# A change to a kernel

A Trainium2 kernel in raw Bass. Each change is traced through the code before it is run; then its result is given, and at the end why.

## The inputs

From the reference program:

~~~python
kernel_name = 'mk_conv_preact_d2_conv_nchw64_r2_6f18e0'
~~~

The reference program's inputs, by name, type and shape:

~~~text
x: float32 [8, 32, 80, 80]
L0_conv_w_off: float32 [18, 32, 3, 3]
L0_conv_b_off: float32 [18]
L0_conv_w_dcn: float32 [32, 32, 3, 3]
L0_conv_b_dcn: float32 [32]
L0_conv_gamma: float32 [32]
L0_conv_beta: float32 [32]
L0_conv_run_mean: float32 [32]
L0_conv_run_var: float32 [32]
L1_conv_w_om1: float32 [27, 32, 3, 3]
L1_conv_b_om1: float32 [27]
L1_conv_w_dcn1: float32 [32, 32, 3, 3]
L1_conv_bn1_g: float32 [32]
L1_conv_bn1_b: float32 [32]
L1_conv_bn1_m: float32 [32]
L1_conv_bn1_v: float32 [32]
L1_conv_w_om2: float32 [27, 32, 3, 3]
L1_conv_b_om2: float32 [27]
L1_conv_w_dcn2: float32 [32, 32, 3, 3]
L1_conv_bn2_g: float32 [32]
L1_conv_bn2_b: float32 [32]
L1_conv_bn2_m: float32 [32]
L1_conv_bn2_v: float32 [32]
~~~

## The kernel

This version passes the check below. Parts that the changes do not touch are left out, as marked.

~~~python
import numpy as np
import concourse.bass as bass
from concourse import mybir
from contextlib import ExitStack
from collections import namedtuple
B, C, H, W = 8, 32, 80, 80
HALVES, IMG = 2, 4
PAIRS = 4
P = IMG * C
R2 = 2 * C
TAPS, GROUPS, TPG = 9, 3, 3
PW = W + 2
LEAD = PW + 2
# ... lines 14 to 20 left out
TR, TC = 16, 8
# ... lines 22 to 24 left out
UNITS = 4
IDXS = UNITS * TAPS
XL = 26 * 256
DENSE = 26
SH = 5
RUN = SH * C
EDGE = 200
WENT = ENTRIES + EDGE
NTB = 3
GBUF = 3
# ... lines 35 to 40 left out
STRIPS, SROWS, SCOLS, SFIRST = 12, 4, 64, 16
WY = 10
TAPW = WY * C
MARGIN, LOWEST, HIGHEST = 3.5, -14, 6
MIXED_C = "xdxdfd" + "xdxfd" * 3, "xdxdfd" + "xdxdf"
WBUILD = range(0, 5), range(5, 9)
# ... lines 47 to 52 stand in the diff
NPAR = 13
# ... lines 54 to 58 left out
REST = tuple(t for t in ALL if t // NT in (0, 4) or t % NT == 4)
# ... lines 60 to 62 left out
def build_program(nc, x, w_off, b_off, w_dcn, par, ident_d, base_y_d, base_x_d, bbase_d, out):
# ... lines 64 to 70 stand in the diff
    ctx = ExitStack()
    with ctx:
# ... lines 73 to 76 left out
        def sem(name):
            return ctx.enter_context(nc.semaphore(name))
        X = sb("X", [P, HALVES, XL])
        PADS = [sb(f"PAD{i}", [P, PADLEN]) for i in range(3)]
        PAD = [p[:, LEAD:] for p in PADS]
# ... lines 82 to 88 left out
        MASK = sb("MASK", [128, UNITS, TAPS])
# ... lines 90 to 96 left out
        GT_C2 = SIDE3[:, 0:2 * IDXS].rearrange("p (n two) -> p n two", two=2)
# ... lines 98 to 103 stand in the diff
        BASE_Y = sb("BASE_Y", [128, NT * TAPS])
        BASE_X = sb("BASE_X", [128, 2 * NT * TAPS])
        BBASE = sb("BBASE", [128, IDXS])
        ARENA = sb("ARENA", [128, 8060])
# ... lines 108 to 117 left out
        def spare(at, n, rows_=128):
            return PADS[1][0:rows_, 5120 + at:5120 + at + n]
        def lent(h, at, n, rows_=128):
            return X[0:rows_, h, at:at + n]
        def lender(p):
            return 1 if p == 0 else 0
# ... lines 124 to 133 stand in the diff
            return [lent(lender(p), 4992, WY1 * TPG * C), arena(5468, WY1 * TPG * C)]
        PRODS1 = {p: [t.rearrange("p (w c) -> p w c", w=WY1) for t in products1(p)] for p in C1_ROWS}
        class Lent:
            def __init__(self, h):
                self.smax = lent(h, 6528, IDXS)
# ... lines 139 to 145 stand in the diff
        XT = PADS[1][0:W, 0:5120]
        PRODS = [t.rearrange("p (w c) -> p w c", w=WY) for t in (arena(4608, 960), arena(5568, 960), spare(0, 960))]
        TY = [t.rearrange("p (n w) -> p n w", w=WY) for t in (arena(6528, 360), spare(960, 360))]
        OFFX = spare(1320, 256).rearrange("p (s n) -> p s n", s=2)
        MASKS = arena(6888, 36).rearrange("p (b k) -> p b k", b=UNITS)
# ... lines 151 to 157 left out
        PXP = spare(1576, 256, 1)
        IOTA = sb("IOTA", [128, WY])[:, :]
        BOFFX = sb("BOFFX", [128, 1])
# ... lines 161 to 164 left out
        BOFF = [sb(f"BOFF{s}", [128, 1]) for s in (L0, C1, C2)]
        WDCN = sb("WDCN", [TPG * C, 3, GROUPS, C])
# ... lines 167 to 175 left out
        BTP = [ps(f"BTP{i}", [128, 512]) for i in range(2)]
        OFF = ps("OFF", [128, 512])
        OFFC, OFFT = OFF[:, 0:256], OFF[:, 256:512]
        WPS = ps("WPS", [128, 512])
        WEIGHTS = [WPS[:, i * IDXS * CORNERS:(i + 1) * IDXS * CORNERS].rearrange("p (n s) -> p n s", s=CORNERS) for i in range(GBUF)]
# ... lines 181 to 187 stand in the diff
        x_first = [sem(f"x_first{c}") for c in range(CHUNKS)]
# ... lines 189 to 206 left out
        prod_used = sem("prod_used")
# ... lines 208 to 228 left out
        const1_ready = sem("const1_ready")
# ... lines 230 to 233 left out
        xo1_stored = sem("xo1_stored")
        tx1_loaded = [sem(f"tx1_loaded{i}") for i in range(2)]
# ... lines 236 to 241 stand in the diff
        pe_go = sem("pe_go")
# ... lines 243 to 247 left out
                self.off_tr = sem(p + "off_tr")
# ... lines 249 to 256 left out
                self.samp_ready = sem(p + "samp_ready")
                self.projected = sem(p + "projected")
                self.out_read = sem(p + "out_read")
# ... lines 260 to 262 left out
        main = Pipe("")
# ... lines 264 to 301 left out
        def strip_row(seg, t):
            return (C1_ROWS[seg.p][0] if seg.kind == "c" else SFIRST) + SROWS * t
        def half_out(seg, t):
            at = LEAD + (strip_row(seg, t // 2) + t % 2 * 2 + 1) * PW + 1
            return PADS[seg.dst][rows(seg.p), at:at + 2 * PW].rearrange("p (r c) -> p r c", c=PW)[:, :, 0:SCOLS]
# ... lines 307 to 315 left out
        def strip4(ap):
            return ap.rearrange("p (r c) -> p r c", c=SCOLS)
# ... lines 318 to 327 left out
        def out_slot(seg, po):
            return OUT[0][:, po * 256:(po + 1) * 256] if seg.z is main else OUT[po][:, 0:256]
        def out_tile(seg, po):
            return out_slot(seg, po)[rows(seg.p), :]
# ... lines 332 to 358 left out
        def mix(on, c, kinds, gseg, at, dseg, at_d, cseg, at_c, then=""):
# ... lines 360 to 427 left out
        def schedule(eng, on):
# ... lines 429 to 442 left out
            for p in C1_ROWS:
# ... lines 444 to 450 left out
                if p < PAIRS - 1:
                    mix(on, c, MIXED_C[0], g, 0, DSEG[p + 1], 0, s, 0)
                    if p == 0:
                        builds_of(on, c, WBUILD[1], KB["w", 1], DSEG[2], True)
                    mix(on, c, MIXED_C[1], g, 12, DSEG[p + 1], 17, s, 4, "f")
                    if p == 2:
                        on.dense_done(c.u)
                    on.norm(3 + p, (p + 1) // 2, (p + 1) % 2, None, c.u)
                    mix(on, c, "f", g, 18, None, 0, s, 6, "f")
                    builds_of(on, c, WBUILD[0], KB["t", p + 1], GSEG[p + 1], False)
                    mix(on, c, "f", g, 19, None, 0, s, 7)
# ... lines 462 to 464 left out
                    mix(on, c, "g", g, 20, None, 0, s, 8)
                    if p == 0:
                        on.spill()
                else:
                    on.finished(ENDS[0])
                    for k, kinds in enumerate(("gf", "ff", "ff")):
                        mix(on, c, kinds, g, 2 * k, None, 0, s, max(0, 2 * k - 1), "f")
                        builds_of(on, c, range(3 * k, 3 * k + 3), KB["t", PAIRS], GSEG[PAIRS], False)
# ... lines 473 to 528 left out
        def turned(seg, t):
            m_out = 2 * NO[seg.s]
            each = 64 if paired(seg, t) else m_out
            return OFFT[:, 0:2 * each].rearrange("p (tt r) -> p tt r", tt=2)[:, :, 0:m_out].rearrange("p tt (im o) -> p tt im o", im=2)
# ... lines 533 to 584 left out
        def _(sp):
# ... lines 586 to 653 left out
            def load_strip(si, tt):
                sp.wait_ge(xo_stored, 64 * (si + 1))
                if si:
# ... lines 657 to 669 stand in the diff
                def lend():
# ... lines 671 to 686 left out
                def dense_done(u):
                    sp.wait_ge(c2_zeroed, 1)
                    load_offset_weights(C2, c2_loaded)
# ... lines 690 to 706 left out
                def prepare(seg, t, q, n, md):
# ... lines 708 to 712 left out
                    if seg.kind in "cs":
                        sp.wait_ge(main.off_evac, n + 1)
                        for tt in range(2):
# ... lines 716 to 722 stand in the diff
# ... lines 723 to 807 left out
        def _(pe):
            class on:
# ... lines 810 to 852 left out
                def columns1(p, built, halves):
# ... lines 854 to 857 left out
                    if halves:
                        pe.wait_ge(weighted1, 18 * halves)
                    start = [column_evacs(p - 1, half) for half in range(2)]
# ... lines 861 to 868 stand in the diff
# ... lines 869 to 886 left out
                def turn_offsets(seg, t, q, n, md):
                    m_out = 2 * NO[seg.s]
# ... lines 889 to 896 stand in the diff
                        last = nc.tensor.transpose(OFFT[:, tt * m_out:(tt + 1) * m_out], OFFS[0:m_out, tt, :], IDENT[0:m_out, 0:m_out])
                    last.then_inc(seg.z.off_tr, 1)
# ... lines 899 to 911 left out
                def convolve_halves(seg, t, q, n, md):
                    z, s = seg.z, seg.s
# ... lines 914 to 920 stand in the diff
                    for k in range(TAPS):
                        for tt in range(2):
# ... lines 923 to 930 stand in the diff
                            else:
                                out_ = out_.rearrange("p (r c) -> p r c", c=TC)
# ... lines 933 to 1022 left out
                def consume_pair(step, dense):
                    for b in range(UNITS):
# ... lines 1025 to 1033 left out
                            on.convolve_after_tile(*dense.prep, step.prep)
# ... lines 1035 to 1116 stand in the diff
                    pe.wait_ge(main.out_read, U_C2 + 2)
                    pe.wait_ge(weighted1, 18 * HALF)
# ... lines 1119 to 1239 left out
        def _(act):
            class on:
# ... lines 1242 to 1251 left out
                def build_step(kb, i, seg, windows, strips=0, pairs=0, halves=0, upto=None):
# ... lines 1253 to 1257 left out
                    nc.scalar.activation(to, block_, ACT.Copy).then_inc(tb_evac[0], 1)
                def finished(u, z=main):
                    pass
# ... lines 1261 to 1271 stand in the diff
                    if halves:
                        act.wait_ge(taps1, 18 * halves)
                    start = sum(len(column_groups(j)[1]) for j in C1_ROWS if j < p)
                    r0, groups = column_groups(p)
# ... lines 1276 to 1287 stand in the diff
                    on.take_offsets(*prep)
# ... lines 1289 to 1327 left out
                def sample(projected, x):
                    act.wait_ge(main.projected, projected)
                    nc.scalar.activation(SAMP[:, x], RED[x][0:TPG * C, 0:GROUPS * 128].rearrange("p (g n) -> p g n", g=GROUPS),
                                         ACT.Copy).then_inc(main.samp_ready, 1)
                def samples_unit(z, v, x):
                    act.wait_ge(z.projected, v + 1)
                    nc.scalar.activation(SAMP[:, x], RED[x][0:TPG * C, 0:GROUPS * 128].rearrange("p (g n) -> p g n", g=GROUPS),
                                         ACT.Copy).then_inc(z.samp_ready, 1)
                def finish(step, projected=None):
                    seg, t, u, po = step.seg, step.t, step.u, step.po
# ... lines 1338 to 1344 stand in the diff
                                             bias=SHF[ps_, s:s + 1], scale=SCL[ps_, s:s + 1]).then_inc(z.out_read, 1)
                    else:
                        act.wait_ge(z.tile_done, u + 1)
                        nc.scalar.activation(T1[ps_, po], out_tile(seg, po), ACT.Relu,
                                             bias=SHF[ps_, s:s + 1], scale=SCL[ps_, s:s + 1]).then_inc(z.out_read, 1)
# ... lines 1350 to 1417 left out
                def dense_done(u):
                    pass
# ... lines 1420 to 1452 left out
                def consume_pair(step, dense):
# ... lines 1454 to 1468 left out
                    if step.ahead:
                        for im in range(2):
                            on.tents1(*step.ahead, im)
# ... lines 1472 to 1497 stand in the diff
                        on.tents1(*step.ahead, 1)
# ... lines 1499 to 1508 left out
        def _(dve):
# ... lines 1510 to 1520 left out
            class on:
# ... lines 1522 to 1569 left out
                def constants1(to, lends):
                    nc.vector.memset(to.one, 1.0)
# ... lines 1572 to 1588 stand in the diff
                            last = nc.vector.scalar_tensor_tensor(out=to.column[:, o:o + 13:6], in0=second.to_broadcast([2, 3]), scalar=c - 1.0,
# ... lines 1590 to 1606 left out
                def columns1(p, built, halves):
# ... lines 1608 to 1612 left out
                    r0, groups = column_groups(p)
# ... lines 1614 to 1620 stand in the diff
                        dve.wait_ge(prep_v, n0 + k)
                    ty, lent_ = TY1[seg.p], LENT[seg.p]
# ... lines 1623 to 1628 stand in the diff
                    nc.vector.tensor_tensor(out=lent_.smax, in0=lent_.smax, in1=FLAT[:, :], op=ALU.max).then_inc(range1_ready, 1)
                    nc.vector.scalar_tensor_tensor(out=lent_.sneg, in0=FLAT[:, :], scalar=-1.0, in1=lent_.sneg, op0=ALU.mult, op1=ALU.max).then_inc(range1_ready, 1)
# ... lines 1631 to 1840 left out
                def scale(z, m, q, b):
                    dve.wait_ge(z.gathered[b], 16 * TAPS * (m + 1))
                    slots = G[:, b].rearrange("p k (s c) -> p (k s) c", s=CORNERS)
                    nc.vector.tensor_tensor(out=slots, in0=slots,
                                            in1=WEIGHTS[q][:, b * TAPS:(b + 1) * TAPS, :].rearrange("p k s -> p (k s)").unsqueeze(2).to_broadcast([128, TAPS * CORNERS, C]),
                                            op=ALU.mult).then_inc(z.scaled, 1)
# ... lines 1847 to 1851 left out
                def part(m, b):
                    g = G[:, b]
                    dve.wait_ge(main.scaled, UNITS * m + b + 1)
                    dve.wait_ge(main.reduced, UNITS * m + b + 1)
                    nc.vector.tensor_tensor(out=PARTS[b % 2][:, :, :, :], in0=g[:, :, 0:2 * C].rearrange("p k (s c) -> p s k c", s=2),
                                            in1=g[:, :, 2 * C:].rearrange("p k (s c) -> p s k c", s=2), op=ALU.add).then_inc(main.summed, 1)
# ... lines 1858 to 1912 left out
                def dense_done(u):
                    dve.wait_ge(main.tile_done, u + 2)
                    nc.vector.memset(WOFF[C2][:, :, :], 0.0).then_inc(c2_zeroed, 1)
                def consume(step):
# ... lines 1917 to 1931 left out
                    if step.prep:
# ... lines 1933 to 1972 stand in the diff
# ... lines 1973 to 1977 left out
                def finish(seg, t, u, po):
                    z, ps_ = seg.z, rows(seg.p)
                    dve.wait_ge(z.out_read, u + 1 + 2)
                    if seg.s == C1:
                        dve.sem_inc(z.tile_done, 1)
                    elif seg.kind == "s":
                        x = x_strip(seg, t)
                        nc.vector.tensor_tensor(out=x, in0=x, in1=strip4(T1[ps_, po]), op=ALU.add).then_inc(z.tile_done, 1)
                    elif seg.kind == "d":
                        x = x_flat(seg, t)
                        nc.vector.tensor_tensor(out=x, in0=x, in1=T1[ps_, po], op=ALU.add).then_inc(z.tile_done, 1)
                        for c in range(16):
                            if last_tile(c) == t - 1:
                                dve.wait_ge(z.tile_done, u + 2)
                                step(nc.vector.bn_stats(out=STATS[ps_, c, :], in_=x_rows(ps_, seg.p // 2, 5 * c, 5 * c + 5)))
                    else:
                        x = x_tile(seg, t)
                        nc.vector.tensor_tensor(out=x, in0=x, in1=flat4(T1[ps_, po]), op=ALU.add).then_inc(z.tile_done, 1)
                def consume_pair(step, dense):
# ... lines 1997 to 2015 left out
                    if step.closes:
                        for now in (step, dense):
                            on.finish(now.seg, now.t, now.u, now.po)
                def weight_window(step, b, gr):
                    dve.wait_ge(prod_used, step.wg + (GROUPS if step.drain and b == 0 else 3 * b + gr + 1))
                    corner = WIN[b // 2][:, b % 2, gr, 0:C]
                    win = bass.AP(corner.tensor, corner.offset, [list(corner.ap[0]), [C, TPG], [RUN, 3], [1, 3 * C]])
                    first = b % 2 * TAPS + TPG * gr
                    w9 = W9[step.q][b // 2][:, first:first + TPG, :].rearrange("p j s -> p (j s)")
                    nc.vector.tensor_tensor(out=PROD[gr].rearrange("p (dy dx) (j c) -> p j dy dx c", dy=3, j=TPG), in0=win.rearrange("p j dy (dx c) -> p j dy dx c", dx=3), in1=w9.rearrange("p (j dy dx) -> p j dy dx", j=TPG, dy=3).unsqueeze(4).to_broadcast([128, TPG, 3, 3, C]), op=ALU.mult).then_inc(prod, 1)
# ... lines 2026 to 2091 left out
        return nc.dram_tensor(name, v.shape, f32, kind="ExternalInput").ap()
# ... lines 2093 to 2113 left out
~~~

## The check

Each version is built for the chip and then run in the instruction-level simulator with its race detector on. The run must end, and the outputs must be finite and agree with the reference within bounds. A version can fail by a data race, a semaphore race, a deadlock, NaN or inf, wrong values, a read of memory that it has not written, or a refusal by the build. The simulator fills memory that was never written with NaN and refuses most reads of bytes that still belong to an earlier tile. The race detector takes semaphore waits and drains, with what follows from them, as order. Queue order serves between TensorE's matmuls and transposes, except in the row-tile case below; on another engine it does not order a compute instruction's write after an earlier compute instruction's read, whatever the distance. It also counts as data races, when nothing orders them, two engines on one PSUM bank and 32-partition quadrant, reads included; two matmuls from different row tiles of one tiling mode into one bank and quadrant; and two Pool instructions in which different Q7 cores both read or both write the same 16 partitions, the cores being counted from each operand's start partition. A wait on an engine's compute instruction covers its earlier compute instructions. Most reads of SBUF or PSUM bytes last written under another tensor's name are refused, padding included.

## Change 1, to the kernel above

~~~diff
--- before.py
+++ after.py
@@ -47,6 +47,8 @@
 C1_ROWS = {0: (32, 48), 1: (32, 48), 2: (32, 48), 3: (32, 64)}
 WY1, BELOW1 = 15, 6
 TAPW1 = WY1 * C
+XW, XSTEP = 64, W - 64
+TX_TAPS = (0, 5), (5, TAPS)
 L0, C1, C2 = 0, 1, 2
 NO = {L0: 18, C1: 27, C2: 27}
 (P_BDCN, P_GAMMA, P_BETA, P_MEAN, P_VAR, P_G1, P_B1, P_M1, P_V1, P_G2, P_B2, P_M2, P_V2) = range(13)
@@ -64,7 +66,7 @@
     f32, i32, u32 = mybir.dt.float32, mybir.dt.int32, mybir.dt.uint32
     ALU, ACT = mybir.AluOpType, mybir.ActivationFunctionType
     xo = [nc.dram_tensor(f"xo{i}", (2, 2, TAPS, 128), f32, kind="Internal") for i in range(2)]
-    xo1 = [nc.dram_tensor(f"xo1_{i}", (2, 2, TAPS, 128), f32, kind="Internal") for i in range(2)]
+    xo1 = [nc.dram_tensor(f"xo1_{i}", (2, 2, TAPS, 2, 64), f32, kind="Internal") for i in range(2)]
     x1 = nc.dram_tensor("x1", (P, H * PW), f32, kind="Internal").ap()
     wtabs = [nc.dram_tensor(f"wtab{h}", (2 * WENT, R2), f32, kind="Internal") for h in range(HALVES)]
     tables = [nc.dram_tensor(f"table{g}", (2 * ENTRIES, R2), f32, kind="Internal").ap() for g in range(2 * PAIRS)]
@@ -98,6 +100,7 @@
         FLAT = sb("FLAT", [128, IDXS])
         OFFS = sb("OFFS", [128, 2, 128])
         SAMP = sb("SAMP", [TPG * C, 2, GROUPS, 128])
+        SAMP_HALF = SAMP[:, 1, 0:2, :]
         T1 = sb("T1", [P, 2, 256])
         TB = [sb(f"TB{i}", [128, 2, BT * R2]) for i in range(NTB)]
         IDENT = sb("IDENT", [128, 128])
@@ -124,10 +127,10 @@
         def lent_at(p):
             first, end = C1_ROWS[p]
             return 2 * C * (end - first + WY1 + 1)
-        XT1 = {p: lent(lender(p), 0, lent_at(p), W).rearrange("p (b y c) -> p b y c", b=2, c=C) for p in C1_ROWS}
-        TX1F = {p: [lent(lender(p), lent_at(p) + 1152 * i, 1152, W) for i in range(2)] for p in C1_ROWS}
-        TX1 = {p: [t.rearrange("p (k n) -> p k n", k=TAPS) for t in TX1F[p]] for p in C1_ROWS}
-        TY1 = {p: lent(lender(p), lent_at(p) + 2304, IDXS * WY1).rearrange("p (n w) -> p n w", w=WY1) for p in C1_ROWS}
+        XT1 = {p: lent(lender(p), 0, lent_at(p)).rearrange("p (b y c) -> p b y c", b=2, c=C) for p in C1_ROWS}
+        TX1F = {p: [lent(lender(p), lent_at(p) + 128 * k0, 128 * (k1 - k0)) for k0, k1 in TX_TAPS] for p in C1_ROWS}
+        TX1 = {p: lent(lender(p), lent_at(p), 128 * TAPS).rearrange("p (k b n) -> p k b n", k=TAPS, b=2) for p in C1_ROWS}
+        TY1 = {p: lent(lender(p), lent_at(p) + 1152, IDXS * WY1).rearrange("p (n w) -> p n w", w=WY1) for p in C1_ROWS}
         def products1(p):
             if p == PAIRS - 1:
                 return [arena(2268 + i * WY1 * TPG * C, WY1 * TPG * C) for i in range(2)]
@@ -139,7 +142,7 @@
                 self.sneg = lent(h, 6564, IDXS)
                 const = lent(h, 6600, 3 + WY1)
                 self.below_row = const[:, 2 + WY1:3 + WY1]
-                self.negp, self.one, self.iota = const[0:W, 0:1], const[0:W, 1:2], const[:, 2:2 + WY1]
+                self.negp, self.one, self.iota = const[:, 0:1], const[:, 1:2], const[:, 2:2 + WY1]
                 self.column = X[96:98, h, 0:256]
                 self.steps = X[96:98, h, 256:256 + SCOLS]
         LENT = {p: Lent(lender(p)) for p in C1_ROWS}
@@ -181,7 +184,6 @@
         RED = [ps(f"RED{i}", [128, 512]) for i in range(2)]
         OUT = [ps(f"OUT{i}", [128, 512]) for i in range(2)]
         TAP = BTP + [OUT[1]]
-        TAPS1 = {p: TAP if p == PAIRS - 1 else BTP for p in C1_ROWS}
         def weights9(bank, at, taps):
             return bank[:, at:at + 9 * taps].rearrange("p (n s) -> p n s", s=9)
         W9 = [[weights9(OUT[1], 0, 18), weights9(OUT[1], 162, 18)], [weights9(OUT[1], 324, 18), weights9(WPS, 288, 18)]]
@@ -236,6 +238,7 @@
         tx1_abs = sem("tx1_abs")
         tx1_ready = sem("tx1_ready")
         taps1 = sem("taps1")
+        group_sampled = sem("group_sampled")
         weighted1 = sem("weighted1")
         xt1_psum = sem("xt1_psum")
         xt1_evac = [sem("xt1_evac_s"), sem("xt1_evac_v")]
@@ -657,13 +660,14 @@
                     sp.wait_ge(taps, 36 * (si - 1) + 18 * (tt + 1))
                 src = bass.AP(xo[si % 2], tt * 2 * TAPS * 128, [[0, W], [1, 2 * TAPS * 128]])
                 sp.dma_start(TXF[tt], src).then_inc(tx_loaded[tt], 16)
-            def load_half(seg, t, im):
-                h = seg.first + t
+            def load_half(seg, t, i):
+                h, (k0, k1) = seg.first + t, TX_TAPS[i]
                 sp.wait_ge(xo1_stored, 64 * (h // 2 + 1))
                 if h:
-                    sp.wait_ge(taps1, 18 * (h - 1) + 9 * (im + 1))
-                src = bass.AP(xo1[h // 2 % 2], (t % 2 * 2 + im) * TAPS * 128, [[0, W], [1, TAPS * 128]])
-                sp.dma_start(TX1F[seg.p][im], src).then_inc(tx1_loaded[im], 16)
+                    sp.wait_ge(taps1, 18 * (h - 1) + 2 * k1)
+                for side in range(2):
+                    src = bass.AP(xo1[h // 2 % 2], ((t % 2 * 2 + side) * TAPS + k0) * 128, [[0, XW], [1, (k1 - k0) * 128]])
+                    sp.dma_start(TX1F[seg.p][i][XW * side:XW * side + XW, :], src).then_inc(tx1_loaded[i], 16)
             class on:
                 def norm(k, h, half, src, u=None):
                     pass
@@ -716,7 +720,8 @@
                             for b in range(2):
                                 first = 64 * tt + b * each + 1
                                 if seg.kind == "c":
-                                    sp.dma_start(xo1[md % 2].ap()[tt, b], OFFS[first:first + 2 * TAPS:2, 1, :]).then_inc(xo1_stored, 16)
+                                    sp.dma_start(xo1[md % 2].ap()[tt, :, :, b].rearrange("h k n -> k h n"),
+                                                 OFFS[first:first + 2 * TAPS:2, 1, :].rearrange("k (h n) -> k h n", h=2)).then_inc(xo1_stored, 16)
                                 else:
                                     sp.dma_start(xo[q].ap()[tt, b], OFFX[first:first + 2 * TAPS:2, 0, :]).then_inc(xo_stored, 16)
                     if seg.kind == "c" and t == 0:
@@ -861,8 +866,10 @@
                     for j, (row, count) in enumerate(groups):
                         pe.wait_ge(xt1_evac[j % 2], start[j % 2] + j // 2)
                         for r in range(count):
-                            at = LEAD + (row + r + 1) * PW + 1
-                            last = nc.tensor.transpose(BTP[j % 2][0:W, r * R2:(r + 1) * R2], PADS[src][ps_, at:at + W], IDENT[ps_, ps_])
+                            for side in range(2):
+                                at = LEAD + (row + r + 1) * PW + 1 + XSTEP * side
+                                last = nc.tensor.matmul(BTP[j % 2][XW * side:XW * side + XW, r * R2:(r + 1) * R2], PADS[src][ps_, at:at + XW],
+                                                        IDENT[ps_, ps_], start=True, stop=True)
                         last.then_inc(xt1_psum, 1)
                 def prepare(*prep):
                     on.convolve(*prep)
@@ -889,8 +896,16 @@
                     pe.wait_ge(seg.z.off_evac, n + 1)
                     pe.sem_inc(pe_go, 1)
                     if paired(seg, t):
-                        offs = OFFX[:, 0, :] if seg.kind == "s" else OFFS[:, int(seg.kind == "c"), :]
                         np_ = 64 + m_out
+                        if seg.kind == "c":
+                            for side in range(2):
+                                for im in range(2):
+                                    out_ = OFFT[64 * im:64 * im + 64, 0:128].rearrange("p (tt r) -> p tt r", tt=2)[:, :, side * 27:(side + 1) * 27]
+                                    pick = IDENT[0:np_, 0:128].rearrange("p (tt r) -> p tt r", tt=2)[:, :, im * 27:(im + 1) * 27]
+                                    last = nc.tensor.matmul(out_, OFFS[0:np_, 1, 64 * side:64 * side + 64], pick, start=True, stop=True)
+                            last.then_inc(seg.z.off_tr, 1)
+                            return
+                        offs = OFFX[:, 0, :] if seg.kind == "s" else OFFS[:, 0, :]
                         nc.tensor.transpose(OFFT[:, 0:np_], offs[0:np_, :], IDENT[0:np_, 0:np_]).then_inc(seg.z.off_tr, 1)
                         return
                     for tt in range(2):
@@ -914,7 +929,7 @@
                     if s == C2:
                         pe.wait_ge(c2_loaded, 16 * IMG)
                     if seg.kind == "c":
-                        pe.wait_ge(const1_ready, 2 if seg.p == 0 else 4)
+                        pe.wait_ge(const1_ready, 4 if seg.p == 0 else 8)
                     m_out = 2 * NO[s]
                     cols = slice(seg.p % 2 * m_out, seg.p % 2 * m_out + m_out)
                     strip = seg.kind in "cs"
@@ -923,8 +938,12 @@
                             out_ = OFFC[64 * tt:64 * tt + m_out, 0:128]
                             if strip:
                                 at = (strip_row(seg, t) + 2 * tt + k // 3) * PW + k % 3
-                                out_ = out_.rearrange("p (r c) -> p r c", c=SCOLS)
                                 in_ = PAD[seg.src][:, at:at + 2 * PW].rearrange("p (r c) -> p r c", c=PW)[:, :, 0:SCOLS]
+                                if seg.kind == "c":
+                                    out_ = out_.rearrange("p (h r c) -> p h r c", h=2, r=2)
+                                    in_ = in_.rearrange("p r (h c) -> p h r c", h=2)
+                                else:
+                                    out_ = out_.rearrange("p (r c) -> p r c", c=SCOLS)
                             elif seg.kind == "d":
                                 at = t * 256 + tt * 128 + (k // 3) * PW + k % 3
                                 in_ = PAD[seg.src][:, at:at + 128]
@@ -1035,82 +1054,96 @@
                         if dense.prep and b == 3:
                             on.turn_offsets(*dense.prep)
                     on.project_pair(step, dense, UNITS - 1)
-                def taps_half(half, im, gr):
+                def taps_half(half, k):
                     seg, t, p, h = half.seg, half.t, half.seg.p, half.i
                     r0, _ = column_groups(p)
-                    if gr == 0:
-                        pe.wait_ge(tx1_ready, 2 * h + im + 1)
-                    for j in range(TPG):
-                        k = TPG * gr + j
-                        c = 18 * h + 9 * im + k
-                        if c >= len(TAPS1[p]):
-                            pe.wait_ge(weighted1, c + 1 - len(TAPS1[p]))
-                        row = strip_row(seg, t // 2) + t % 2 * 2 + k // 3 - 1 - BELOW1 - r0
-                        nc.tensor.matmul(TAPS1[p][c % len(TAPS1[p])][:, 0:TAPW1], TX1[p][im][:, k, :],
-                                         XT1[p][:, im, row:row + WY1, :].rearrange("p w c -> p (w c)"),
-                                         start=True, stop=True).then_inc(taps1, 1)
-                def reduce_half(half, im, gr):
-                    if gr == 0:
-                        pe.wait_ge(main.samp_ready, half.v + (2, 4)[im])
-                    at = 6 * half.i + 3 * im + gr
-                    pe.wait_ge(weighted1, 3 * (at + 1))
+                    for i, (k0, _) in enumerate(TX_TAPS):
+                        if k == k0:
+                            pe.wait_ge(tx1_ready, 2 * h + i + 1)
+                    if h or k:
+                        pe.wait_ge(weighted1, 18 * h + 2 * k)
+                    row = strip_row(seg, t // 2) + t % 2 * 2 + k // 3 - 1 - BELOW1 - r0
+                    for side in range(2):
+                        ps_ = slice(XW * side, XW * side + XW)
+                        for im in range(2):
+                            last = nc.tensor.matmul(BTP[side][64 * im:64 * im + 64, 0:TAPW1], TX1[p][ps_, k, im, :],
+                                                    XT1[p][ps_, im, row:row + WY1, :].rearrange("p w c -> p (w c)"),
+                                                    start=True, stop=True)
+                        last.then_inc(taps1, 1)
+                def reduce_half(half, side, gr):
+                    if side == 0 and gr == 0:
+                        pe.wait_ge(main.samp_ready, half.v + 2)
+                    pe.wait_ge(weighted1, 18 * half.i + 2 * TPG * (gr + 1) - 1 + side)
+                    out_ = RED[1][0:TPG * C, side * 128:(side + 1) * 128]
                     for w in range(WY1):
-                        last = nc.tensor.matmul(RED[1][0:TPG * C, gr * 128:(gr + 1) * 128],
-                                                PRODS1[half.seg.p][at % 2][:, w, :], IDENT[:, :],
+                        last = nc.tensor.matmul(out_, PRODS1[half.seg.p][side][:, w, :], IDENT[:, :],
                                                 start=(w == 0), stop=(w == WY1 - 1), is_transpose=True)
                     last.then_inc(prod_used, 1)
                 def turn_unit(step, b):
                     pe.wait_ge(main.summed, UNITS * step.i + b + 1 + UNITS)
-                    pe.wait_ge(main.samp_ready, step.v + (1, 3, 5, 6)[b])
+                    pe.wait_ge(main.samp_ready, step.v + (1, 3, 4, 5)[b])
                     on.add_parts(RED[0], b)
-                def project_units(step, units, sampled):
-                    pe.wait_ge(main.samp_ready, step.v + sampled)
-                    for b, x, po, _ in units:
-                        if b == 0:
-                            pe.wait_ge(main.out_read, step.u + 2)
+                def project_tile(step, b):
+                    pe.wait_ge(main.samp_ready, step.v + (3, 4, 5, 6)[b])
+                    if b == 0:
+                        pe.wait_ge(main.out_read, step.u + 2)
+                    at = step.seg.p % 2 * R2 + b % 2 * C
                     for gr in range(GROUPS):
-                        for b, x, po, tt in units:
-                            at = step.seg.p % 2 * R2 + b % 2 * C
-                            last = nc.tensor.matmul(out_slot(step.seg, po)[at:at + C, tt * 128:(tt + 1) * 128], WDCN[:, C1, gr, :],
-                                                    SAMP[:, x, gr, :], start=(gr == 0), stop=(gr == GROUPS - 1))
-                            if gr == GROUPS - 1:
-                                last.then_inc(main.projected, 1)
+                        last = nc.tensor.matmul(out_slot(step.seg, step.po)[at:at + C, b // 2 * 128:(b // 2 + 1) * 128], WDCN[:, C1, gr, :],
+                                                SAMP[:, 0, gr, :], start=(gr == 0), stop=(gr == GROUPS - 1))
+                    last.then_inc(main.projected, 1)
+                def project_half(half, gr):
+                    if gr < GROUPS - 1:
+                        pe.wait_ge(group_sampled, 2 * half.i + gr + 1)
+                    else:
+                        pe.wait_ge(main.samp_ready, half.v + 8)
+                    if gr == 0:
+                        pe.wait_ge(main.out_read, half.u + 2)
+                    for im in range(2):
+                        at = half.seg.p % 2 * R2 + im * C
+                        last = nc.tensor.matmul(out_slot(half.seg, half.po)[at:at + C, 0:128].rearrange("p (h n) -> p h n", h=2), WDCN[:, C1, gr, :],
+                                                SAMP_HALF[:, :, 64 * im:64 * im + 64], start=(gr == 0), stop=(gr == GROUPS - 1))
+                        if gr == GROUPS - 1:
+                            last.then_inc(main.projected, 1)
                 def consume_both(step, half):
                     for e in tb_evac:
                         pe.wait_ge(e, step.built)
                     for side, e in enumerate(xt1_evac):
                         pe.wait_ge(e, column_evacs(half.seg.p, side))
-                    tiles = [(b, 0, step.po, b // 2) for b in range(UNITS)]
-                    halves = [(im, 1, half.po, 0) for im in range(2)]
-                    on.taps_half(half, 0, 0)
+                    on.taps_half(half, 0)
                     if step.prep:
                         on.convolve(*step.prep)
-                    on.taps_half(half, 0, 1)
-                    on.reduce_half(half, 0, 0)
+                    on.taps_half(half, 1)
                     if step.prep:
                         on.turn_offsets(*step.prep)
-                    on.taps_half(half, 0, 2)
+                    on.taps_half(half, 2)
                     on.turn_unit(step, 0)
+                    on.reduce_half(half, 0, 0)
+                    on.taps_half(half, 3)
+                    on.reduce_half(half, 1, 0)
+                    on.project_tile(step, 0)
+                    on.taps_half(half, 4)
+                    on.turn_unit(step, 1)
+                    on.project_half(half, 0)
+                    on.taps_half(half, 5)
+                    on.project_tile(step, 1)
                     on.reduce_half(half, 0, 1)
-                    on.taps_half(half, 1, 0)
-                    on.reduce_half(half, 0, 2)
-                    on.project_units(step, tiles[0:1], 3)
-                    on.turn_unit(step, 1)
-                    on.taps_half(half, 1, 1)
-                    on.reduce_half(half, 1, 0)
-                    on.project_units(step, [tiles[1], halves[0]], 5)
+                    on.taps_half(half, 6)
+                    on.reduce_half(half, 1, 1)
+                    on.taps_half(half, 7)
+                    on.turn_unit(step, 2)
+                    on.project_half(half, 1)
+                    on.taps_half(half, 8)
                     if half.prep:
                         on.convolve_after_tile(*half.prep, step.prep)
-                    on.taps_half(half, 1, 2)
-                    on.turn_unit(step, 2)
-                    on.reduce_half(half, 1, 1)
-                    on.project_units(step, tiles[2:3], 6)
+                    on.project_tile(step, 2)
+                    on.reduce_half(half, 0, 2)
                     on.turn_unit(step, 3)
                     on.reduce_half(half, 1, 2)
+                    on.project_tile(step, 3)
                     if half.prep:
                         on.turn_offsets(*half.prep)
-                    on.project_units(step, tiles[3:4], 7)
-                    on.project_units(step, halves[1:2], 8)
+                    on.project_half(half, 2)
                 def dense_done(u):
                     pass
                 def calibrate(n):
@@ -1261,11 +1294,11 @@
                 def ended(seg, u):
                     act.wait_ge(seg.z.tile_done, u + 2)
                 def lend():
-                    act.wait_ge(const1_ready, 2)
+                    act.wait_ge(const1_ready, 4)
                 def give_back(halves, u):
                     pass
                 def spill():
-                    act.wait_ge(const1_ready, 4)
+                    act.wait_ge(const1_ready, 8)
                 def unlend(halves):
                     pass
                 def columns1(p, built, halves):
@@ -1276,12 +1309,12 @@
                     for j, (row, count) in list(enumerate(groups))[0::2]:
                         act.wait_ge(xt1_psum, start + j + 1)
                         nc.scalar.activation(XT1[p][:, :, row - r0:row - r0 + count, :],
-                                             BTP[0][0:W, 0:count * R2].rearrange("p (y b c) -> p b y c", y=count, b=2), ACT.Copy).then_inc(xt1_evac[0], 1)
-                def tents1(seg, t, im):
-                    h, tx = seg.first + t, TX1F[seg.p][im]
-                    act.wait_ge(tx1_loaded[im], 16 * (h + 1))
+                                             BTP[0][:, 0:count * R2].rearrange("p (y b c) -> p b y c", y=count, b=2), ACT.Copy).then_inc(xt1_evac[0], 1)
+                def tents1(seg, t, i):
+                    h, tx = seg.first + t, TX1F[seg.p][i]
+                    act.wait_ge(tx1_loaded[i], 32 * (h + 1))
                     nc.scalar.activation(tx, tx, ACT.Abs, bias=LENT[seg.p].negp).then_inc(tx1_abs, 1)
-                    act.wait_ge(tx1_abs, 2 * h + im + 1)
+                    act.wait_ge(tx1_abs, 2 * h + i + 1)
                     nc.scalar.activation(tx, tx, ACT.Relu, bias=LENT[seg.p].one, scale=-1.0).then_inc(tx1_ready, 1)
                 def prepare(*prep):
                     on.offsets(*prep)
@@ -1338,7 +1371,8 @@
                     z, s, ps_ = seg.z, seg.s, rows(seg.p)
                     act.wait_ge(z.projected, step.v + UNITS + 2 if projected is None else step.v + projected)
                     if seg.kind == "c":
-                        nc.scalar.activation(half_out(seg, t), strip4(out_tile(seg, po)[:, 0:128]), ACT.Gelu,
+                        nc.scalar.activation(half_out(seg, t).rearrange("p r (h c) -> p r h c", h=2),
+                                             out_tile(seg, po)[:, 0:128].rearrange("p (h r c) -> p r h c", h=2, r=2), ACT.Gelu,
                                              bias=SHF[ps_, s:s + 1], scale=SCL[ps_, s:s + 1]).then_inc(z.out_read, 1)
                     elif s == C1:
                         nc.scalar.activation(pad_tile(seg, t), flat4(out_tile(seg, po)), ACT.Gelu,
@@ -1472,26 +1506,34 @@
                 def consume_both(step, half):
                     def tile_sample(b):
                         act.wait_ge(main.reduced, UNITS * step.i + b + 1 + 2)
-                        on.sample(step.v + (1, 3, 4, 6)[b], 0)
-                    def half_sample(im):
-                        act.wait_ge(prod_used, step.wg + 3 * im + 3 + GROUPS)
-                        on.sample(step.v + (2, 5)[im], 1)
+                        on.sample(step.v + (1, 3, 4, 5)[b], 0)
+                    def half_sample(gr):
+                        act.wait_ge(prod_used, step.wg + 2 * (gr + 1) + GROUPS)
+                        if gr == 0:
+                            act.wait_ge(main.projected, step.v + 2)
+                        from_ = RED[1][0:TPG * C, 0:256].rearrange("p (h n) -> p h n", h=2)
+                        last = nc.scalar.activation(SAMP_HALF, from_, ACT.Copy)
+                        if gr < GROUPS - 1:
+                            last.then_inc(group_sampled, 1)
+                        else:
+                            last.then_inc(main.samp_ready, 2)
                     if step.prep:
                         on.offsets(*step.prep)
                     tile_sample(0)
+                    half_sample(0)
+                    tile_sample(1)
                     if step.prep:
                         on.mask(*step.prep)
-                    half_sample(0)
-                    tile_sample(1)
+                    half_sample(1)
+                    tile_sample(2)
                     if half.prep:
                         on.offsets(*half.prep)
-                    tile_sample(2)
+                    if step.ahead:
+                        on.tents1(*step.ahead, 0)
                     tile_sample(3)
-                    half_sample(1)
+                    half_sample(2)
                     if half.prep:
                         on.mask(*half.prep)
-                    if step.ahead:
-                        on.tents1(*step.ahead, 0)
                     on.finish(step, 8)
                     on.finish(half, 8)
                     if step.ahead:
@@ -1572,17 +1614,26 @@
                     for w in range(WY1):
                         nc.vector.memset(to.iota[:, w:w + 1], float(w))
                     nc.vector.memset(to.column[:, 128:256], 0.0)
-                    nc.vector.tensor_copy(to.below_row, BASE_Y[:, 0:1])
-                    for c in range(TC):
-                        nc.vector.tensor_scalar(to.steps[:, c:SCOLS:TC], BASE_X[96:98, 0:SCOLS // TC * TAPS:TAPS], float(c), None, ALU.add)
-                    last = nc.vector.scalar_tensor_tensor(out=to.negp, in0=BASE_Y[0:W, 0:1], scalar=-float(TC), in1=BASE_X[0:W, 0:1],
+                    half_cols, half_taps = SCOLS // 2, SCOLS // 2 // TC * TAPS
+                    for side in range(2):
+                        for c in range(TC):
+                            nc.vector.tensor_scalar(to.steps[:, side * half_cols + c:(side + 1) * half_cols:TC],
+                                                    BASE_X[96:98, side * half_taps:(side + 1) * half_taps:TAPS], float(c - XSTEP * side), None, ALU.add)
+                    last = nc.vector.tensor_scalar(to.below_row, BASE_Y[:, 0:1], float(XW // TC), -float(XW // TC), ALU.is_ge, ALU.mult)
+                    last.then_inc(const1_ready, 1)
+                    dve.wait_ge(const1_ready, 4 * lends + 1)
+                    nc.vector.tensor_tensor(out=to.below_row, in0=to.below_row, in1=BASE_Y[:, 0:1], op=ALU.add).then_inc(const1_ready, 1)
+                    dve.wait_ge(const1_ready, 4 * lends + 2)
+                    last = nc.vector.scalar_tensor_tensor(out=to.negp, in0=to.below_row, scalar=-float(TC), in1=BASE_X[:, 0:1],
                                                           op0=ALU.mult, op1=ALU.subtract)
                     last.then_inc(const1_ready, 1)
-                    dve.wait_ge(const1_ready, 2 * lends + 1)
-                    nc.vector.tensor_scalar(to.below_row, to.below_row, float(SCOLS // TC), float(BELOW1), ALU.is_ge, ALU.add)
+                    dve.wait_ge(const1_ready, 4 * lends + 3)
+                    nc.vector.tensor_scalar(to.below_row, to.below_row, float(half_cols // TC), float(BELOW1), ALU.is_ge, ALU.add)
                     first, second = IDENT[96:98, 96:97], IDENT[96:98, 97:98]
-                    nc.vector.tensor_scalar(to.column[:, 0:128].rearrange("p (r c) -> p r c", r=2),
-                                            to.steps.unsqueeze(1).to_broadcast([2, 2, SCOLS]), first, second, ALU.mult, ALU.add)
+                    for side in range(2):
+                        nc.vector.tensor_scalar(to.column[:, 64 * side:64 * side + 64].rearrange("p (r c) -> p r c", r=2),
+                                                to.steps[:, side * half_cols:(side + 1) * half_cols].unsqueeze(1).to_broadcast([2, 2, half_cols]),
+                                                first, second, ALU.mult, ALU.add)
                     for c in range(3):
                         at = 128 + 2 * c + 1
                         for o in (at, at + 27):
@@ -1614,7 +1665,7 @@
                     for j, (row, count) in list(enumerate(groups))[1::2]:
                         dve.wait_ge(xt1_psum, start + j + 1)
                         nc.vector.tensor_copy(XT1[p][:, :, row - r0:row - r0 + count, :],
-                                              BTP[1][0:W, 0:count * R2].rearrange("p (y b c) -> p b y c", y=count, b=2)).then_inc(xt1_evac[1], 1)
+                                              BTP[1][:, 0:count * R2].rearrange("p (y b c) -> p b y c", y=count, b=2)).then_inc(xt1_evac[1], 1)
                 def prepare_half_strips(seg, t, q, n, cs):
                     prep_v, n0 = seg.z.prep_v, PREP * n
                     def after(k):
@@ -1623,6 +1674,12 @@
                     spread = [128, IDXS, WY1]
                     dve.wait_ge(mask1, cs + 1)
                     after(0)
+                    places = turned(seg, t)[:, :, :, 1:2 * TAPS:2]
+                    most, least = (m.rearrange("p (tt side k) -> p tt side k", tt=2, side=2) for m in (lent_.smax, lent_.sneg))
+                    nc.vector.scalar_tensor_tensor(out=most[:, :, 0], in0=places[:, :, 0], scalar=float(WY1 - XW), in1=most[:, :, 0],
+                                                   op0=ALU.add, op1=ALU.max)
+                    nc.vector.scalar_tensor_tensor(out=least[:, :, 1], in0=places[:, :, 1], scalar=-1.0, in1=least[:, :, 1],
+                                                   op0=ALU.mult, op1=ALU.max)
                     nc.vector.tensor_scalar(FLAT[:, :].rearrange("p (tt im k) -> p tt im k", tt=2, im=2), turned(seg, t)[:, :, :, 0:2 * TAPS:2],
                                             lent_.below_row, None, ALU.add).then_inc(prep_v, 1)
                     after(1)
@@ -1933,40 +1990,42 @@
                         on.prepare(*step.prep)
                     if step.closes:
                         on.finish(seg, step.t, u, po)
-                def weight_half(half, im, k):
+                def weight_half(half, k):
                     gr, j, p = k // TPG, k % TPG, half.seg.p
-                    at, c = 3 * im + gr, 18 * half.i + 9 * im + k
-                    if j == 0:
-                        dve.wait_ge(prod_used, half.wg + GROUPS + max(0, at - 1))
-                    dve.wait_ge(taps1, c + 1)
-                    nc.vector.tensor_tensor(
-                        out=PRODS1[p][(6 * half.i + at) % 2][:, :, j * C:(j + 1) * C],
-                        in0=TAPS1[p][c % len(TAPS1[p])][:, 0:TAPW1].rearrange("p (w c) -> p w c", w=WY1),
-                        in1=TY1[p][:, (half.t % 2 * 2 + im) * TAPS + k, :].unsqueeze(2).to_broadcast([128, WY1, C]),
-                        op=ALU.mult).then_inc(weighted1, 1)
+                    for side in range(2):
+                        at = 2 * gr + side
+                        if j == 0:
+                            dve.wait_ge(prod_used, half.wg + GROUPS + max(0, at - 1))
+                        dve.wait_ge(taps1, 18 * half.i + 2 * k + side + 1)
+                        nc.vector.tensor_tensor(
+                            out=PRODS1[p][side][:, :, j * C:(j + 1) * C],
+                            in0=BTP[side][:, 0:TAPW1].rearrange("p (w c) -> p w c", w=WY1),
+                            in1=TY1[p][:, (half.t % 2 * 2 + side) * TAPS + k, :].unsqueeze(2).to_broadcast([128, WY1, C]),
+                            op=ALU.mult).then_inc(weighted1, 1)
                 def consume_both(step, half):
                     m, q = step.i, step.q
                     dve.wait_ge(main.prep_v, PREP * step.n)
-                    for im in range(2):
-                        b = 2 * im
-                        on.weight_half(half, im, 0)
-                        on.scale(main, m, q, b)
-                        on.weight_half(half, im, 1)
-                        on.part(m, b)
-                        on.weight_half(half, im, 2)
-                        on.weight_half(half, im, 3)
-                        on.weight_half(half, im, 4)
-                        on.scale(main, m, q, b + 1)
-                        on.weight_half(half, im, 5)
-                        if im == 0:
-                            for tile_ in step.before:
-                                on.finish(*tile_)
-                        on.weight_half(half, im, 6)
-                        on.part(m, b + 1)
-                        on.weight_half(half, im, 7)
-                        on.weight_half(half, im, 8)
-                        if im == 0 and step.prep:
-                            on.locate(*step.prep)
+                    on.weight_half(half, 0)
+                    on.scale(main, m, q, 0)
+                    on.weight_half(half, 1)
+                    on.part(m, 0)
+                    on.weight_half(half, 2)
+                    on.scale(main, m, q, 1)
+                    on.weight_half(half, 3)
+                    on.part(m, 1)
+                    on.weight_half(half, 4)
+                    for tile_ in step.before:
+                        on.finish(*tile_)
+                    on.weight_half(half, 5)
+                    if step.prep:
+                        on.locate(*step.prep)
+                    on.scale(main, m, q, 2)
+                    on.weight_half(half, 6)
+                    on.part(m, 2)
+                    on.weight_half(half, 7)
+                    on.scale(main, m, q, 3)
+                    on.weight_half(half, 8)
+                    on.part(m, 3)
                     if step.prep:
                         on.index(*step.prep)
                         on.weigh(*step.prep)
~~~

### Trace

1. Hunks in order:
- New constants XW=64, XSTEP=16, TX_TAPS=(0,5),(5,9).
- `xo1` becomes (2,2,9,2,64).
- `SAMP_HALF` is a view of `SAMP[:, 1, 0:2]`.
- `XT1`, `TX1F`, `TX1`, `TY1` and the `Lent` views `negp` and `one` take all 128 partitions of X.
- `TAPS1` goes; semaphore `group_sampled` comes.
- `load_half` issues two DMAs per tap range on `tx1_loaded`; the `xo1` store is reordered.
- `columns1` uses matmuls into two column tiles of BTP; `turn_offsets` uses four matmuls into OFFT; `const1_ready` goes from 2 to 4 per lend.
- `convolve_halves` permutes the output columns.
- `taps_half`, `reduce_half`, `project_tile`, `project_half`, `consume_both` are rewritten on PE.
- ACT: `tents1`, the GELU output view, `half_sample`. DVE: `constants1`, range updates, `weight_half`, `consume_both`.

2. Lent space. Per partition, old TX1F took 2×1152 and TY1 started at +2304. New TX1F takes 640+512=1152 and TY1 starts at +1152, so the region shrinks. `TX1F[1]` starts at 128·5=640, matching `TX1[:, 5]`. Partitions 80..127 are now written: XT1 by both evacuations, over `BTP[0][:, ...]` and `BTP[1][:, ...]`, and TX1F by the side-1 DMA on 64..127.

3. `columns1`. For side 0 and side 1 the outputs are BTP partitions 0..63 and 64..127, with stationary `PADS[src][ps_, at:at+64]` and moving `IDENT[ps_, ps_]`. K is 64 on one row tile for a given p, so one bank sees two column tiles and one row tile. Each matmul is a complete group with `start=True`, and the Trainium skill's PSUM page says such a clear touches bits, not data. The write-then-evacuate protocol by `xt1_psum` is unchanged. Closed.

4. `taps_half`. Side 0 reads rows 0..63 and writes BTP[0]; side 1 reads rows 64..127 and writes BTP[1]. Do two row tiles meet in one bank? No, the bank index is the side. Reuse: for h=0, k=1 the wait is weighted1 ≥ 2, that is both sides of k=0 weighted. For k=8 it is 16; for h=1, k=0 it is 18. `weight_half` waits taps1 ≥ 2k+side+1, and at k=8, side 1 that is 18. Counts agree.

5. TX reloads. `load_half` for h≥1 waits taps1 ≥ 18(h−1)+2·5 or +2·9: the taps of the range are consumed. Two DMAs of 16 each give 32 per h, and `tents1` waits 32(h+1). Agrees. `const1_ready`: increments on below_row, the add, negp and the printed final part; waits at 4·lends+1, +2, +3. The final increment is in left-out lines, and it was the second before, now the fourth. Agrees.

6. Sampling counts with v=step.v. At the start of the step `samp_ready` stands at v+2. Tiles 0..3 bring 3, 4, 5, 6 and the last half sample adds 2 to 8. `project_tile` waits (3,4,5,6); `turn_unit` waits (1,3,4,5); `project_half(2)` waits half.v+8. The removed `reduce_half` waited half.v+2 before im=0 and half.v+4 before im=1, while the removed ACT order tile, half, tile, tile, tile, half gave 3,4,5,6,7,8; so half.v equals step.v. `group_sampled` gets 2 per half and is waited 2i+1, 2i+2. Overwriting SAMP_HALF by `half_sample(1)`: it waits prod_used of `reduce_half(half, 1, 1)`, issued on PE after `project_half(half, 0)`, and the TensorE page says matmuls complete in program order. Closed.

7. `project_half` groups. Does the half's open group survive the tile projections placed between? Both tiles use main counters, so `out_slot` gives `OUT[0]`, differing only in po columns. The loop `for p in C1_ROWS` mixes g with s while building `GSEG[p + 1]`'s tables, which points to g and s being of the same p; the construction itself is left out. With p=0: `project_half(half, 0)` opens groups in quadrants 0 and 1. `project_tile(step, 1)` then issues `start=True` in quadrant 1 of OUT[0]. The PSUM page of the Trainium skill says this clears the bits of the whole bank on that quadrant. `project_half(half, 1)` with start=False then overwrites im=1's partial. `project_tile(step, 2)` does the same to im=0, and `project_tile(step, 3)` to im=1 again. The half ends with group 2 alone. The old code paired tiles[1] with halves[0], in different quadrants, and never left one open across a start in its own quadrant. On a chip this is a wrong-value fault, if the run gets that far.

8. Does the run get that far? The new wait is `pe.wait_ge(main.out_read, half.u + 2)` at gr 0. The meaning of u: DVE `finish` waits `z.out_read, u + 1 + 2`, so tile u's own read brings out_read to u+3, and u+2 means that every earlier tile was read. `project_tile` waits step.u+2, which is the state before the step.

9. What is half.u? In `consume_pair`, `for now in (step, dense)` finishes each with its own `now.u`, and each finish adds one to `tile_done` and reads a T1 that ACT wrote; the second must therefore have u one above the first, though both share v. In `consume_both`, ACT runs `on.finish(step, 8)` then `on.finish(half, 8)`, each raising out_read by one, and DVE's `finish` for each needs its own count. By that numbering half.u = step.u+1. The construction of half is left out.

10. Running that: for step.u=U, `project_half(half, 0)` waits out_read ≥ U+3. Only ACT's finish(step) brings it there, and that waits `projected ≥ step.v + 8`. At this point projected is v+2 from before plus 1 from `project_tile(step, 0)`, that is v+3. The remaining five increments come from `project_tile` 1..3 and `project_half(2)`, all later on PE's queue. PE waits for ACT and ACT for PE. The removed `project_units` always used `step.u + 2`, also for halves[0], so this circle was absent before.

11. On the numbering of step 9 the circle closes at the first `f` step on every schedule, before any half output is read, so the fault of step 7 would be masked. If half.u equalled step.u, the wait would be redundant and step 7's fault would show instead. The forecast is a hang, with step 7's fault as the alternative.

Verdict before the run: it deadlocks (chance of passing: 5 in 100).

### Result

The version deadlocked.

~~~text
DeadlockException: Deadlock detected!
simulate(): machine quiescent with 17 timeline(s) still parked — deadlock:
  Core 0: ACT waits for DVE, DVE waits for PE, PE waits for ACT.
  The program has branches, so an instruction said to be still to come may never run.
  Core 0: ACT is stuck at I-75746 (Activation, kernel.py:1357): prep_v (Sem172) is 481 and must be >= 483. DVE I-86713 (TensorTensor, kernel.py:1757) would add 1, but comes 3 instructions after I-86708, where DVE is stuck; 2646 more instructions would add to it.
  Core 0: DVE is stuck at I-86708 (TensorTensor, kernel.py:2000): taps1 (Sem160) is 10 and must be >= 11. PE I-16264 (Matmult, kernel.py:1069) would add 1, but comes 4 instructions after I-16259, where PE is stuck; 709 more instructions would add to it.
  Core 0: PE is stuck at I-16259 (Matmult, kernel.py:1104): out_read (Sem184) is 34 and mu
~~~

## Trying a fix

Steps 9 and 10 name this circle: PE is stuck in `project_half` at `out_read` 34 (required count cut off). DVE's `taps1` 10 and ACT's `prep_v` 481 follow. Step 7's accumulation fault lies behind it, so the patch mends that too: `project_tile` must not clear an open half.

~~~diff
--- before.py
+++ after.py
@@ -1091,5 +1091,5 @@
                     for gr in range(GROUPS):
                         last = nc.tensor.matmul(out_slot(step.seg, step.po)[at:at + C, b // 2 * 128:(b // 2 + 1) * 128], WDCN[:, C1, gr, :],
-                                                SAMP[:, 0, gr, :], start=(gr == 0), stop=(gr == GROUPS - 1))
+                                                SAMP[:, 0, gr, :], start=(gr == 0 and b < 2), stop=(gr == GROUPS - 1))
                     last.then_inc(main.projected, 1)
                 def project_half(half, gr):
@@ -1098,6 +1098,4 @@
                     else:
                         pe.wait_ge(main.samp_ready, half.v + 8)
-                    if gr == 0:
-                        pe.wait_ge(main.out_read, half.u + 2)
                     for im in range(2):
                         at = half.seg.p % 2 * R2 + im * C
@@ -1125,7 +1123,7 @@
                     on.taps_half(half, 4)
                     on.turn_unit(step, 1)
-                    on.project_half(half, 0)
                     on.taps_half(half, 5)
                     on.project_tile(step, 1)
+                    on.project_half(half, 0)
                     on.reduce_half(half, 0, 1)
                     on.taps_half(half, 6)
~~~

`project_tile(step, 0)` already waits for `step.u + 2` earlier on PE, so both output slots stay guarded. Tiles 0 and 1 finish before the half opens; tiles 2 and 3 then find cleared bits in disjoint columns and overwrite without clearing. `project_half(half, 0)` still precedes `reduce_half(half, 0, 1)`, so RED[1] stays ordered. The remaining risk is another fault hidden by the early stop, perhaps in left-out preparation waits. Chance of passing: 72 in 100.

The patched version stopped with an error in the simulator.

~~~text
RuntimeError: I-16377: start=False matmul into OUT0 outside an open accumulation group in that PSUM bank (none started, already stopped, or the data belongs to another group): missing start=True?
~~~

### A second try, on top of the first

The `out_read` deadlock is gone; the patch for the fault behind it fell short. The run refuses a `start=False` matmul into OUT0 that lies outside an open group: likely `project_half(half, 2)`, since tiles 2 and 3 have stopped in its quadrants by then ("already stopped"). In this patch tiles must therefore start their own groups, and the half's three groups run with no tile between. That needs 3 x 256 sample columns after tile 3. SAMP has 2 x 3 x 128 = 768, but tiles use slot 0 until then. Slot 1 takes group 0 and one side of group 1; the other side and group 2 wait in RED[1], then enter slot 0. `reduce_half` takes over the `group_sampled` waits that ordered its RED[1] writes.

~~~diff
--- before.py
+++ after.py
@@ -101,5 +101,5 @@
         OFFS = sb("OFFS", [128, 2, 128])
         SAMP = sb("SAMP", [TPG * C, 2, GROUPS, 128])
-        SAMP_HALF = SAMP[:, 1, 0:2, :]
+        SAMP_HALF = SAMP[:, :, :, :].rearrange("p x g n -> p (x g) n")
         T1 = sb("T1", [P, 2, 256])
         TB = [sb(f"TB{i}", [128, 2, BT * R2]) for i in range(NTB)]
@@ -1075,5 +1075,8 @@
                         pe.wait_ge(main.samp_ready, half.v + 2)
                     pe.wait_ge(weighted1, 18 * half.i + 2 * TPG * (gr + 1) - 1 + side)
-                    out_ = RED[1][0:TPG * C, side * 128:(side + 1) * 128]
+                    if side == 0 and gr:
+                        pe.wait_ge(group_sampled, 2 * half.i + gr)
+                    at = gr % 2 * 2 + side
+                    out_ = RED[1][0:TPG * C, at * 128:(at + 1) * 128]
                     for w in range(WY1):
                         last = nc.tensor.matmul(out_, PRODS1[half.seg.p][side][:, w, :], IDENT[:, :],
@@ -1091,17 +1094,14 @@
                     for gr in range(GROUPS):
                         last = nc.tensor.matmul(out_slot(step.seg, step.po)[at:at + C, b // 2 * 128:(b // 2 + 1) * 128], WDCN[:, C1, gr, :],
-                                                SAMP[:, 0, gr, :], start=(gr == 0 and b < 2), stop=(gr == GROUPS - 1))
+                                                SAMP[:, 0, gr, :], start=(gr == 0), stop=(gr == GROUPS - 1))
                     last.then_inc(main.projected, 1)
-                def project_half(half, gr):
-                    if gr < GROUPS - 1:
-                        pe.wait_ge(group_sampled, 2 * half.i + gr + 1)
-                    else:
-                        pe.wait_ge(main.samp_ready, half.v + 8)
+                def project_half(half):
+                    pe.wait_ge(main.samp_ready, half.v + 8)
                     for im in range(2):
                         at = half.seg.p % 2 * R2 + im * C
-                        last = nc.tensor.matmul(out_slot(half.seg, half.po)[at:at + C, 0:128].rearrange("p (h n) -> p h n", h=2), WDCN[:, C1, gr, :],
-                                                SAMP_HALF[:, :, 64 * im:64 * im + 64], start=(gr == 0), stop=(gr == GROUPS - 1))
-                        if gr == GROUPS - 1:
-                            last.then_inc(main.projected, 1)
+                        for gr in range(GROUPS):
+                            last = nc.tensor.matmul(out_slot(half.seg, half.po)[at:at + C, 0:128].rearrange("p (h n) -> p h n", h=2), WDCN[:, C1, gr, :],
+                                                    SAMP_HALF[:, 4 - 2 * gr:6 - 2 * gr, 64 * im:64 * im + 64], start=(gr == 0), stop=(gr == GROUPS - 1))
+                        last.then_inc(main.projected, 1)
                 def consume_both(step, half):
                     for e in tb_evac:
@@ -1125,5 +1125,4 @@
                     on.taps_half(half, 5)
                     on.project_tile(step, 1)
-                    on.project_half(half, 0)
                     on.reduce_half(half, 0, 1)
                     on.taps_half(half, 6)
@@ -1131,5 +1130,4 @@
                     on.taps_half(half, 7)
                     on.turn_unit(step, 2)
-                    on.project_half(half, 1)
                     on.taps_half(half, 8)
                     if half.prep:
@@ -1142,5 +1140,5 @@
                     if half.prep:
                         on.turn_offsets(*half.prep)
-                    on.project_half(half, 2)
+                    on.project_half(half)
                 def dense_done(u):
                     pass
@@ -1508,8 +1506,9 @@
                     def half_sample(gr):
                         act.wait_ge(prod_used, step.wg + 2 * (gr + 1) + GROUPS)
-                        if gr == 0:
-                            act.wait_ge(main.projected, step.v + 2)
-                        from_ = RED[1][0:TPG * C, 0:256].rearrange("p (h n) -> p h n", h=2)
-                        last = nc.scalar.activation(SAMP_HALF, from_, ACT.Copy)
+                        if gr != 1:
+                            act.wait_ge(main.projected, step.v + (2 if gr == 0 else 6))
+                        first, end, to = ((0, 2, 4), (3, 4, 3), (0, 3, 0))[gr]
+                        from_ = RED[1][0:TPG * C, 128 * first:128 * end].rearrange("p (h n) -> p h n", n=128)
+                        last = nc.scalar.activation(SAMP_HALF[:, to:to + end - first, :], from_, ACT.Copy)
                         if gr < GROUPS - 1:
                             last.then_inc(group_sampled, 1)
~~~

Each group in OUT[0] now closes before another starts in its quadrant. The last copy waits for `projected` at `step.v + 6`, so tile 3 has read slot 0; `finish` waits for 8 before the next step writes it. `reduce_half` waits at the places where `project_half` stood, so no new circle appears. No memory is added. The risk is a later fault in code that neither run has reached. Chance of passing: 77 in 100.

The patched version passed the check.

The pass shows the deadlock and the `start=False` refusal gone; step 7's fault itself was never run, nor was a chip. The patch cures, giving up `project_half` between tiles. "At the places where `project_half` stood" is wrong: the second wait moved from after `turn_unit(step, 2)` to `reduce_half(half, 0, 2)`. "Must therefore start" is this patch's choice, not a rule of the chip's bits. "With no tile between" is too strict: a tile in another quadrant may run while a group is open, as `tiles[1]` and `halves[0]` did before the change.

## Why change 1 failed

Rule, from the code: a wait must not precede, on one queue, work that the awaited increment needs. Before the change `project_units` waited `step.u + 2`, which only earlier readers raise. A chip would hang too: the Trainium skill's page on debugging hangs names unsatisfiable semaphore waits as a cause (not run).

The second rule is the check's: in this kernel a matmul with `start=False` must lie inside an accumulation group that is open, and not already stopped, in its PSUM bank and quadrant. The Trainium skill's PSUM page lets such a matmul add where the bits are set and overwrite where they are clear, and gives `last_mm` no effect; the simulator refuses it here. Before the change each call closed its groups, and `tiles[1]` and `halves[0]` lay in different quadrants.

The trace in hindsight. The forecast was right. Steps 8 to 10 decided it, and recounted, their counts hold. One clause of step 9 is too wide: not each finish reads a T1, since DVE's `finish` under `seg.s == C1` only raises `tile_done`; the numbering does not rest on that clause.

Step 9's numbering rested on inference, since half's construction is left out; the stall on `out_read` bears it out. Step 10's circle omits DVE: ACT was parked earlier, on `prep_v`, and would have met the `projected` wait later.

Step 7's second fault, a group left open across `start=True` in its own quadrant, was not run as the change wrote it. It assumes equal `p` for step and half, also left out. The first try met a refusal by the simulator instead. The patched version lacks the fault: the half's three tap groups run together after `project_tile(step, 3)`.

To carry over. When a wait is added or its count is raised on a queue, find the instruction that brings the semaphore to that count, and check whether that instruction needs completions issued later on the same queue, directly or through other engines. When an accumulation group is left open, check too that no other matmul with `start=True` runs in its bank and quadrant before it closes.
